# A change to a kernel

A Trainium2 kernel in raw Bass. Each change is traced through the code before it is run; then its result is given, and at the end why.

## The kernel

This version passes the check below. Parts that the changes do not touch are left out, as marked.

~~~python
from contextlib import ExitStack
import concourse.bass as bass
from concourse import mybir
ALU = mybir.AluOpType
ACT = mybir.ActivationFunctionType
F32 = mybir.dt.float32
F32R = mybir.dt.float32r
I32 = mybir.dt.int32
P = 128
EPS = 1e-5
QUANT = 1.0 / 127.0
SUB = 32
A0, A1, A2, S0, FG, FU, FO0, FO1 = range(8)
def wait(eng, sem, value):
    if isinstance(value, int) and value <= 0:
        return
    eng.wait_ge(sem, value)
def delta_block_kernel(nc, x, dn_g, dn_b, gates_w, gates_b, lr_w, lr_b, out_w, out_b, mn_g, mn_b,
                       w1, b1, w2, b2, w_gate, w_up, w_down, out):
    NS, T, C = x.shape
    H = w_gate.shape[0]
    TB, CB, HB = T // P, C // P, H // P
# ... lines 23 to 27 left out
    NSUB = T // SUB
# ... lines 29 to 32 left out
    xhT_d = nc.dram_tensor("xhT_scratch", [NS, P, 2 * CB * T], F32, kind="Internal").ap()
# ... lines 34 to 46 left out
    with ExitStack() as ctx:
        def sb(name, shape, dt=F32, c=ctx):
            return c.enter_context(nc.sbuf_tensor(name, shape, dt))
        held = []
        def sem(name):
            held.append(nc.alloc_semaphore(name=name))
            return held[-1]
# ... lines 54 to 59 left out
        ps = ctx.enter_context(nc.psum_tensor("ps", [P, 8, 512], F32))
# ... lines 61 to 80 left out
        xhT = sb("xhT", [P, 2, CB, T], F32R)
# ... lines 82 to 89 left out
        late = sb("late", [P, 6, T])
# ... lines 91 to 109 left out
        def split_matmul(pe, dst, a2, a_at, b2, b_at, start, stop, before=None, **kw):
# ... lines 111 to 122 left out
        def invert_step(eng, lanes, m, q):
# ... lines 124 to 130 left out
                eng.reciprocal(inv_diag, low[:, 0:SUB * SUB:SUB + 1]).then_inc(dinv, 1)
                return
            if q == 1:
                eng.wait_ge(dinv, m + 1)
                eng.tensor_tensor(low3, low3, inv_diag.unsqueeze(2).broadcast_to([P, SUB, SUB]), ALU.mult).then_inc(scaled_, 1)
                return
            j, half = (q - 2) // 2, q % 2
            n, w = SUB - 1 - j, j + 1
            t3 = tmp[:, 0:n * w].rearrange("p (r c) -> p r c", c=w)
            if half == 0:
                if j == 0:
                    eng.wait_ge(scaled_, m + 1)
                wait(eng, subd, m * (SUB - 1) + j)
                eng.tensor_tensor(t3, low3[:, j + 1:SUB, j:j + 1].broadcast_to([P, n, w]),
                                  inv3[:, j:j + 1, 0:w].broadcast_to([P, n, w]), ALU.mult).then_inc(prod, 1)
            else:
                eng.wait_ge(prod, m * (SUB - 1) + j + 1)
                eng.tensor_tensor(inv3[:, j + 1:SUB, 0:w], inv3[:, j + 1:SUB, 0:w], t3,
                                  ALU.subtract).then_inc(subd, 1)
        def invert_flip(eng, lanes, m, done):
            low, inv, subd = lanes[0], lanes[1], lanes[-1]
            eng.wait_ge(subd, (SUB - 1) * (m + 1))
            eng.tensor_copy(low[:, :].rearrange("p (r c) -> p r c", c=SUB),
                            inv[:, :].rearrange("p (r c) -> p c r", c=SUB)).then_inc(done, 1)
        def lane_sems(tag):
            return tuple(sem(what + tag) for what in ("low_in", "inv_zero", "dinv", "low_scaled", "prod", "subd"))
        def load_diag(sp, n, done):
            diag = bass.AP(tensor=gg_d.tensor, offset=gg_d[n].offset + OFF, ap=[[GW + 1, P], [P, TB], [1, 1]])
            with nc.allow_non_contiguous_dma(reason="one diagonal"):
                sp.dma_start(dg[:, :].unsqueeze(2), diag).then_inc(done, 16)
        def key_scales(pool, n, loaded_, n_loaded, made, count):
            ri, r = rho[:, n % 2, 0, :], rho[:, n % 2, 1, :]
            s_, b_, l_ = (rs[:, n % 2, q, :] for q in range(3))
            pool.wait_ge(loaded_, n_loaded)
            pool.tensor_tensor(ri, dg[:, :], mhalf4[:, :], ALU.pow).then_inc(made[0], 1)
            pool.wait_ge(made[0], count)
            pool.tensor_tensor(r, dg[:, :], ri, ALU.mult).then_inc(made[1], 1)
            pool.tensor_tensor(l_, scal[:, n, S_LR, :], ri, ALU.mult)
            pool.wait_ge(made[1], count)
            pool.tensor_tensor(s_, scal[:, n, S_S, :], r, ALU.mult)
            pool.tensor_tensor(b_, scal[:, n, S_B, :], r, ALU.mult).then_inc(made[2], 1)
        def keep_busy(pe, bank, count):
            for _ in range(count):
                pe.matmul(ps[:, bank, 0:P], ones[:, :], ones[:, :], start=True, stop=True)
        gates_v = gates_w.rearrange("(k p) o -> p k o", p=P)
        def col(v):
            return v.rearrange("(k p) -> p k", p=P)
        def row(v):
            return v.rearrange("(a c) -> a c", a=1)
        dcol = sb("dcol", [P, 2, CB])
        with ExitStack() as pre:
            KW = C + 2
            wall = sb("wallk", [P, CB, KW], c=pre)
            brow = sb("browk", [1, 2], c=pre)
            diff = sb("diff", [P, CB], c=pre)
            diff_bc = sb("diff_bc", [P, CB, P], c=pre)
            wg = sb("wgk", [P, CB, C], c=pre)
            kcol = sb("kcol", [P, CB], c=pre)
            kbias = sb("kbias", [P, 2, CB], c=pre)
            spare = sb("spare", [P, TB], c=pre)
            lrow = sb("lrow", [P, 2], c=pre)
            wlr = sb("wlr", [P, CB, 2], c=pre)
            wkT = sb("wkT", [P, CB, C], c=pre)
# ... lines 194 to 199 stand in the diff
            wg_done, kcol_ps, kcol_done = sem("wg_done"), sem("kcol_ps"), sem("kcol_done")
            kbias_done = sem("kbias_done")
            lrow_ps, lrow_done, wlr_done = sem("lrow_ps"), sem("lrow_done"), sem("wlr_done")
            wkT_ps, wkT_ev, s_ps, s_hi, s_lo = sem("wkT_ps"), sem("wkT_ev"), sem("s_ps"), sem("s_hi"), sem("s_lo")
            lr_hi, lr_lo = sem("lr_hi"), sem("lr_lo")
            id_done, x32_zero = sem("id_done"), sem("x32_zero")
            T0, P0, G0 = 0, 2, 4
            def setup_sp(sp):
                load_x(sp, 0)
                with nc.allow_non_contiguous_dma(reason="a few columns, once"):
                    sp.dma_start(wall[:, :, 0:C], gates_v[:, :, C:2 * C]).then_inc(loaded, 16)
                    sp.dma_start(dcol[:, 0, :], col(dn_g)).then_inc(loaded, 16)
                    sp.dma_start(dcol[:, 1, :], col(dn_b)).then_inc(loaded, 16)
                    sp.dma_start(kbias[:, 0, :], col(gates_b)[:, CB:2 * CB]).then_inc(loaded, 16)
                    sp.wait_ge(pads, 2)
                    sp.dma_start(wall[:, :, C:C + 1], lr_w.rearrange("(k p) o -> p k o", p=P)).then_inc(loaded, 16)
                    sp.dma_start(brow[:, 0:1], row(lr_b)).then_inc(loaded, 16)
            def setup_pool(pool):
                pool.memset(wall[:, :, C:KW], 0.0).then_inc(pads, 1)
                pool.memset(brow[:, :], 0.0).then_inc(pads, 1)
                pool.memset(ones[:, :], 1.0).then_inc(ones_set, 1)
                pool.wait_ge(ones_set, 1)
                pool.affine_select(out=ident[:, :], in_=ones[:, :], compare_op=ALU.is_equal, fill=0.0,
                                   base=0, pattern=[[-1, P]], channel_multiplier=1).then_inc(id_done, 1)
                pool.memset(upper[:, :], 0.0).then_inc(zeroed, 1)
                pool.wait_ge(zeroed, 1)
                for a in range(QPB - 1):
                    pool.memset(upper[a * SUB:(a + 1) * SUB, (a + 1) * SUB:P], -1.0).then_inc(minus, 1)
                pool.wait_ge(minus, QPB - 1)
                pool.memset(eps4[:, :], EPS)
                pool.memset(mhalf4[:, :], -0.5)
                pool.memset(zero4[:, :], 0.0)
                pool.memset(one4[:, :], 1.0)
                pool.memset(x32[:, :, :], 0.0).then_inc(x32_zero, 1)
                pool.memset(xT32[:, :, :], 0.0).then_inc(x32_zero, 1)
                pool.wait_ge(x32_zero, 2)
                pool.wait_ge(id_done, 1)
            def setup_dve(dve):
                dve.wait_ge(ones_set, 1)
                dve.wait_ge(loaded, 6 * 16)
                dve.tensor_tensor(diff[:, :], dcol[:, 1, :], dcol[:, 0, :], ALU.subtract).then_inc(diff_done, 1)
                dve.wait_ge(diff_done, 1)
                for k in range(CB):
                    dve.tensor_scalar(diff_bc[:, k, :], ones[:, :], diff[:, k:k + 1], None,
                                      ALU.mult).then_inc(diff_bc_done, 1)
                for k in range(CB):
                    dve.tensor_scalar(wg[:, k, :], wall[:, k, 0:C], dcol[:, 0, k:k + 1], None, ALU.mult).then_inc(wg_done, 1)
                dve.tensor_scalar(kbias[:, 1, :], kbias[:, 0, :], 1.0 / C, None, ALU.mult).then_inc(kbias_done, 1)
            def setup_kcol(dve):
                dve.wait_ge(kbias_done, 1)
                dve.wait_ge(kcol_ps, 1)
                dve.scalar_tensor_tensor(out=kcol[:, :], in0=ps[:, P0, 0:CB], scalar=1.0 / C, in1=kbias[:, 1, :],
                                         op0=ALU.mult, op1=ALU.add).then_inc(kcol_done, 1)
            def setup_lr(dve):
                dve.wait_ge(lrow_ps, 1)
                dve.tensor_scalar(lrow[:, :], ps[:, P0 + 1, 0:2], 1.0 / C, None, ALU.mult).then_inc(lrow_done, 1)
                dve.wait_ge(lrow_done, 1)
                for k in range(CB):
                    dve.scalar_tensor_tensor(out=wlr[:, k, :], in0=wall[:, k, C:KW], scalar=dcol[:, 0, k:k + 1],
# ... lines 259 to 264 stand in the diff
                    dve.tensor_tensor(pT2[q][1][:, :, 0:2], wlr[:, :, :], pT2[q][0][:, :, 0:2].bitcast(F32),
                                      ALU.subtract).then_inc(lr_lo, 1)
            def s_bank():
                return ps[:, G0 + 1, :].rearrange("p (k c) -> p k c", c=C)
            def setup_s(dve):
                dve.wait_ge(s_hi, 1)
                dve.tensor_tensor(s2[1][:, :, :], s_bank(), s2[0][:, :, :].bitcast(F32), ALU.subtract).then_inc(s_lo, 1)
            def setup_act(act):
                act.wait_ge(ones_set, 1)
                act.activation(spare[:, :], ones[:, 0:TB], ACT.Identity)
                act.wait_ge(wkT_ps, 1)
                act.wait_ge(kcol_done, 1)
                for o in range(CB):
                    act.activation(wkT[:, o, :], ps[:, G0, o * C:(o + 1) * C], ACT.Identity, scale=1.0,
                                   bias=kcol[:, o:o + 1]).then_inc(wkT_ev, 1)
            def act_s(act):
                act.wait_ge(s_ps, 1)
                act.activation(s2[0][:, :, :], s_bank(), ACT.Copy).then_inc(s_hi, 1)
            def setup_pe(pe):
                pe.wait_ge(ones_set, 1)
                keep_busy(pe, G0 + 3, 14)
                pe.wait_ge(loaded, 6 * 16)
                pe.wait_ge(ones_set, 1)
                pe.wait_ge(diff_done, 1)
                for o in range(CB):
                    for k in range(CB):
                        mm = pe.matmul(ps[:, P0, o:o + 1], wall[:, k, o * P:(o + 1) * P], diff[:, k:k + 1],
                                       start=(k == 0), stop=(k == CB - 1))
                mm.then_inc(kcol_ps, 1)
                pe.wait_ge(id_done, 1)
                pe.wait_ge(wg_done, CB)
                for o in range(CB):
                    for k in range(CB):
                        mm = pe.transpose(ps[:, G0, o * C + k * P:o * C + (k + 1) * P], wg[:, k, o * P:(o + 1) * P], ident[:, :])
                mm.then_inc(wkT_ps, 1)
                keep_busy(pe, G0 + 3, 6)
                pe.wait_ge(diff_bc_done, CB)
                for k in range(CB):
                    pe.matmul(ps[:, P0 + 1, 0:2], diff_bc[:, k, :], wall[:, k, C:KW], start=(k == 0), stop=False)
                pe.matmul(ps[:, P0 + 1, 0:2], ones[0:1, :], brow[:, :], start=False, stop=True).then_inc(lrow_ps, 1)
                pe.wait_ge(wkT_ev, CB)
                for m in range(CB):
                    for o in range(CB):
                        mm = pe.matmul(ps[:, G0 + 1, m * C:(m + 1) * C], wkT[:, o, m * P:(m + 1) * P], wkT[:, o, :],
                                       start=(o == 0), stop=(o == CB - 1))
                mm.then_inc(s_ps, 1)
            xk = sb("xk", [P, 3, TB, C], c=pre)
            bst = sb("bst", [P, 2, TB, 6], c=pre)
            mv = sb("mv", [P, 2, TB, 2], c=pre)
# ... lines 314 to 319 stand in the diff
            lstep, ln_rest = sems("lstep", 6), sem("ln_rest")
            xhT_ps, xhT_hi, xhT_lo = sems("xhT_ps", CB), sems("xhT_hi", CB), sems("xhT_lo", CB)
            pT_ps, pT_hi, pT_lo = sems("pT_ps", CB), sems("pT_hi", CB), sems("pT_lo", CB)
            g_ps, g_act, g_dve = sem("g_ps"), sem("g_act"), sem("g_dve")
            def load_x(sp, n):
                sp.dma_start(xk[:, n % 3, :, :], x_v[n]).then_inc(x_in[n % 3], 16)
            def store_xhT(sp, n):
                for k in range(CB):
                    sp.wait_ge(xhT_lo[k], n + 1)
                sp.dma_start(xhT_d[n], xhTk[n % 3][:, :, :, :].bitcast(F32).rearrange("p h k t -> p (h k t)")).then_inc(xhT_out[n % 3], 16)
            def store_gram(sp, n):
                if n < NS - 1:
                    sp.wait_ge(g_act, n + 1)
                    sp.wait_ge(g_dve, n + 1)
                for a in range(QPB):
                    sp.dma_start(low_v[n][a], ggk[n % 2][a * SUB:(a + 1) * SUB, OFF:GW].rearrange("p (j c) -> p j c", c=P)
                                 [:, :, a * SUB:(a + 1) * SUB]).then_inc(low_out[n % 2], 16)
                sp.dma_start(gg_d[n], ggk[n % 2]).then_inc(gg_out[n % 2], 16)
            def keys_sp(sp):
                for n in range(1, 3):
                    load_x(sp, n)
                sp.wait_ge(xh_done, 1)
                load_x(sp, 3)
                store_xhT(sp, 0)
                for n in range(NS):
                    if n >= 2:
                        store_gram(sp, n - 2)
                    if n + 4 < NS:
                        sp.wait_ge(xh_done, n + 2)
                        load_x(sp, n + 4)
                    if n + 1 < NS:
                        store_xhT(sp, n + 1)
                    if n < INTS_FIRST:
                        load_weights(sp, n)
                    elif n < INTS_FIRST + INTS:
                        load_ints(sp, n - INTS_FIRST)
                    if n == GROUP + 2:
                        load_low(sp)
                    if n == INV_LAST + 1:
                        store_inv(sp)
                    if n == INV_LAST + 2:
                        load_first(sp)
            def stats(dve, n):
                dve.wait_ge(x_in[n % 3], 16 * (n // 3 + 1))
                wait(dve, ln_rest, n - 1)
                for j in range(TB):
                    bn = dve.bn_stats(bst[:, 0, j, :], xk[:, n % 3, j, :])
                bn.then_inc(bn_done, 1)
                dve.wait_ge(bn_done, n + 1)
                dve.tensor_copy(bst[:, 1, :, :], bst[:, 0, :, :]).then_inc(bn_copied, 1)
                dve.wait_ge(bn_copied, n + 1)
                for j in range(TB):
                    agg = dve.bn_aggr(mv[:, n % 2, j, :], bst[:, 1, j, :])
                agg.then_inc(mv_done, 1)
            def dve_xhT(dve, n):
                for k in range(CB):
                    dve.wait_ge(xhT_hi[k], n + 1)
                    dve.tensor_tensor(xhTk2[n % 3][1][:, k, :], ps[:, T0 + k, :], xhTk2[n % 3][0][:, k, :].bitcast(F32),
                                      ALU.subtract).then_inc(xhT_lo[k], 1)
            def dve_pT(dve, n):
                for k in range(CB):
                    dve.wait_ge(pT_hi[k], n + 1)
                    dve.tensor_tensor(pT2[n % 2][1][:, k, 2:2 + T], ps[:, P0 + k, :], pT2[n % 2][0][:, k, 2:2 + T].bitcast(F32),
                                      ALU.subtract).then_inc(pT_lo[k], 1)
            grams = ps[:, G0:G0 + TB, :]
            def blocks(n):
                return ggk[n % 2].rearrange("p (j c) -> p j c", c=P)
            def stored(eng, n):
                wait(eng, gg_out[n % 2], 16 * (n // 2))
                wait(eng, low_out[n % 2], 16 * QPB * (n // 2))
            def act_g(act, n):
                act.wait_ge(g_ps, n + 1)
                stored(act, n)
                act.activation(ggk[n % 2][:, P:P + 2 * C].rearrange("p (j c) -> p j c", c=C), grams[:, 2:4, 2:2 + C], ACT.Copy)
                act.activation(blocks(n)[:, LOWER + 2, :], grams[:, 2, 2 + C:2 + C + P], ACT.Copy)
                act.activation(scal[:, n, S_LR, 2:4].unsqueeze(2), grams[:, 2:4, 0:1], ACT.Copy).then_inc(g_act, 1)
            def dve_g(dve, n):
                dve.wait_ge(g_ps, n + 1)
                stored(dve, n)
                dve.tensor_copy(blocks(n)[:, 0:LOWER + 2:LOWER + 1, :], grams[:, 1, 2:2 + C].rearrange("p (j c) -> p j c", c=P))
                dve.tensor_copy(blocks(n)[:, LOWER - 1:LOWER + 4:4, :],
                                grams[:, 0, 2 + P:2 + P + C].rearrange("p (j c) -> p j c", c=P))
                dve.tensor_copy(blocks(n)[:, LOWER, :], grams[:, 0, 2:2 + P])
                dve.tensor_copy(scal[:, n, S_LR, 0:2].unsqueeze(2), grams[:, 0:2, 0:1]).then_inc(g_dve, 1)
            def keys_dve(dve):
                stats(dve, 0)
                setup_dve(dve)
# ... lines 407 to 415 stand in the diff
                    dve_pT(dve, n)
                    if n + 1 < NS:
                        dve_xhT(dve, n + 1)
                    if n + 3 < NS:
                        stats(dve, n + 3)
                    prep_dve(dve, n - PREP)
                    if n == INV_FIRST - 1:
                        for q in range(2):
                            invert_step(dve, lanes0, 0, q)
                dve_g(dve, NS - 2)
                dve_g(dve, NS - 1)
            def act_xhT(act, n):
# ... lines 428 to 438 stand in the diff
                    wait(act, xhT_ps[k], n)
                for j in range(TB):
                    op = act.activation(xh[:, j, :], xk[:, n % 3, j, :], ACT.Identity,
                                        scale=scal[:, n, S_S, j:j + 1], bias=scal[:, n, S_B, j:j + 1])
                op.then_inc(xh_done, 1)
            def keys_act(act):
                make_xh(act, 0)
                act_s(act)
                act_xhT(act, 0)
                make_xh(act, 1)
                for n in range(NS):
                    if n >= 2:
                        act_g(act, n - 2)
                    act_pT(act, n)
                    if n + 1 < NS:
                        act_xhT(act, n + 1)
                    if n + 2 < NS:
                        make_xh(act, n + 2)
                    prep_act(act, n - PREP)
                act_g(act, NS - 2)
                act_g(act, NS - 1)
            def norms(pool, n):
                m, v = mv[:, n % 2, :, 0], mv[:, n % 2, :, 1]
                L = [lns[:, q, :] for q in range(4)]
                s_, b_, r1, sh = (scal[:, n, q, :] for q in (S_S, S_B, S_R1, S_SH))
                pool.wait_ge(mv_done, n + 1)
                pool.tensor_scalar(L[0], v, 1.0 + EPS, EPS * EPS, ALU.mult, ALU.add).then_inc(lstep[0], 1)
                pool.wait_ge(lstep[0], n + 1)
                pool.tensor_tensor(s_, L[0], mhalf4[:, :], ALU.pow).then_inc(lstep[1], 1)
                pool.wait_ge(lstep[1], n + 1)
                pool.tensor_tensor(L[1], s_, m, ALU.mult).then_inc(lstep[2], 1)
                pool.wait_ge(lstep[2], n + 1)
                pool.tensor_scalar(b_, L[1], -1.0, 1.0, ALU.mult, ALU.add).then_inc(ln_done, 1)
                pool.tensor_scalar(L[2], v, EPS, None, ALU.add).then_inc(lstep[3], 1)
                pool.wait_ge(lstep[3], n + 1)
                pool.tensor_tensor(r1, L[2], mhalf4[:, :], ALU.pow).then_inc(lstep[4], 1)
                pool.wait_ge(lstep[4], n + 1)
                pool.tensor_tensor(L[3], m, r1, ALU.mult).then_inc(lstep[5], 1)
                pool.wait_ge(lstep[5], n + 1)
                pool.tensor_scalar(sh, L[3], -1.0, None, ALU.mult).then_inc(ln_rest, 1)
            def keys_pool(pool):
                for n in range(3):
                    norms(pool, n)
                for n in range(NS):
                    if n + 3 < NS:
                        norms(pool, n + 3)
                    prep_pool(pool, n - PREP)
                    if n == INV_FIRST - 2:
                        invert_start(pool, lanes0, 0)
                    for q in range(2 + INV_EACH * (n - INV_FIRST), 2 + INV_EACH * (n - INV_FIRST + 1)):
                        if 2 <= q < INV_STEPS:
                            invert_step(pool, lanes0, 0, q)
                        elif q == INV_STEPS:
                            invert_flip(pool, lanes0, 0, flipped0)
                key_scales(pool, 0, first_in, 16 * FIRST, first_rho, 1)
            def pe_xhT(pe, n):
                pe.wait_ge(xh_done, n + 1)
                for k in range(CB):
                    wait(pe, xhT_lo[k], n)
                prep_evicted(pe, n - 2 - PREP)
                for k in range(CB):
                    for j in range(TB):
                        mm = pe.transpose(ps[:, T0 + k, j * P:(j + 1) * P], xh[:, j, k * P:(k + 1) * P], ident[:, :])
                    mm.then_inc(xhT_ps[k], 1)
            def pe_pT(pe, n):
                for m in range(CB):
                    wait(pe, pT_lo[m], n)
                    split_matmul(pe, ps[:, P0 + m, :], s2, [(slice(None), k, slice(m * P, (m + 1) * P)) for k in range(CB)],
                                 xhTk2[n % 3], [(slice(None), k, slice(None)) for k in range(CB)], True, True,
                                 before=None if m else lambda k: pe.wait_ge(xhT_lo[k], n + 1)).then_inc(pT_ps[m], 1)
            def pe_gram(pe, n):
                wait(pe, g_act, n)
                wait(pe, g_dve, n)
                def row(j, bank, at, c0, w, before=None):
                    return split_matmul(pe, ps[:, G0 + bank, at:at + w],
                                        xhTk2[n % 3], [(slice(None), k, slice(j * P, (j + 1) * P)) for k in range(CB)],
                                        pT2[n % 2], [(slice(None), k, slice(c0, c0 + w)) for k in range(CB)], True, True,
                                        before=before)
# ... lines 517 to 523 stand in the diff
                pe.wait_ge(s_lo, 1)
                for n in range(NS):
                    pe_pT(pe, n)
                    if n + 1 < NS:
# ... lines 528 to 533 stand in the diff
                pe_gram(pe, NS - 1)
                keep_busy(pe, P0, 5)
            lanes0 = (sb("low0", [P, SUB * SUB], c=pre), sb("inv0", [P, SUB * SUB], c=pre),
                      sb("tmp0", [P, SUB // 2 * SUB // 2], c=pre)) + lane_sems("_first")
            inv_out, first_in, first_rho = sem("inv_out_first"), sem("first_in"), sems("first_rho", 3)
            FIRST = 2 * QPB + 4
            INV_FIRST, INV_EACH = GROUP + 4, 4
            INV_LAST = INV_FIRST + (INV_STEPS - 2) // INV_EACH
            flipped0 = sem("flipped_first")
            assert INV_LAST + 2 < NS
            QV = 2 * C
            wqv = sb("wqv", [P, CB, QV], c=pre)
            bqv = sb("bqv", [P, 2, QV // P], c=pre)
            qcol = sb("qcol", [P, QV // P], c=pre)
            mcol = sb("mcol", [P, 3, CB], c=pre)
            wo = sb("wo", [P, CB, C], c=pre)
            w1raw = sb("w1raw", [P, CB, C], c=pre)
            borow = sb("borow", [P, C], c=pre)
            wscaled = sb("wscaled", [P, CB, QV], c=pre)
            wvT = sb("wvT", [P, CB, C], c=pre)
            wqT = sb("wqT", [P, CB, C], c=pre)
            wvo = sb("wvo", [P, CB, C], c=pre)
            wqk = sb("wqk", [P, CB, C], c=pre)
            w1f = sb("w1f", [P, CB, C], c=pre)
            w2f = sb("w2f", [P, CB, C], c=pre)
            b1w = sb("b1w", [P, CB], c=pre)
            w_loaded, ints_in, ints_f = sem("w_loaded"), sem("ints_in"), sem("ints_f")
            scaled = sem("scaled")
            w_shift_ps, w_shift_done, bqv_done = sem("w_shift_ps"), sem("w_shift_done"), sem("bqv_done")
            tq_ps, tq_done, vo_ps, vo_done = sem("tq_ps"), sem("tq_done"), sem("vo_ps"), sem("vo_done")
            qk_ps, qk_done = sem("qk_ps"), sem("qk_done")
            b1_ps, b1_sb, b1_done, w1_done, bo_done = sem("b1_ps"), sem("b1_sb"), sem("b1_done"), sem("w1_done"), sem("bo_done")
            w_split_hi, w_split_done = sem("w_split_hi"), sem("w_split_done")
            LOADS = 11
            whole = ((w2f, w22, None, 0), (w1f, w12, w1_done, CB), (wqk, wqk2, qk_done, 1), (wvo, wvo2, vo_done, 1))
            PREP = 8
            SPLIT_AT = 6
            def piece(q):
                return ps[:, T0 + 1, q * P:(q + 1) * P]
            pieces = ps[:, T0 + 1, :].rearrange("p (q c) -> p q c", c=P)
            def four(t):
                return t.rearrange("p (q c) -> p q c", c=P)
            def load_low(sp):
                lows_stored(sp, GROUP)
                sp.dma_start(lanes0[0][:, :], low_slot[0]).then_inc(lanes0[3], 16)
            def store_inv(sp):
                sp.wait_ge(flipped0, 1)
                sp.dma_start(inv_slot[0], lanes0[1][:, :]).then_inc(inv_out, 16)
                sp.dma_start(invT_slot[0], lanes0[0][:, :]).then_inc(inv_out, 16)
            def load_weights(sp, part):
                small = (
                    (wqv[:, :, 0:C], gates_v[:, :, 0:C]), (wqv[:, :, C:QV], gates_v[:, :, 2 * C:3 * C]),
                    (bqv[:, 0, 0:CB], col(gates_b)[:, 0:CB]), (bqv[:, 0, CB:2 * CB], col(gates_b)[:, 2 * CB:3 * CB]),
                    (mcol[:, 0, :], col(mn_g)), (mcol[:, 1, :], col(mn_b)), (mcol[:, 2, :], col(b1)),
                    (wo[:, :, :], out_w.rearrange("(k p) o -> p k o", p=P)),
                    (w1raw[:, :, :], w1.rearrange("(k p) o -> p k o", p=P)),
                    (w2f[:, :, :], w2.rearrange("(k p) o -> p k o", p=P)),
                    (borow[:, :], row(out_b).partition_broadcast(P)),
                )
                assert len(small) == LOADS
                with nc.allow_non_contiguous_dma(reason="a few columns, once"):
                    for dst, src in small[2 * part:2 * part + 2]:
                        sp.dma_start(dst, src).then_inc(w_loaded, 16)
                if part == 5:
                    sp.dma_start(b2_bc[:, :], row(b2).partition_broadcast(P)).then_inc(ints_in, 16)
# ... lines 599 to 619 left out
            def finish_sp(sp):
                for q in range(3):
                    sp.wait_ge(xhT_out[q], 16 * ((NS + 2 - q) // 3))
                sp.wait_ge(w_loaded, LOADS * 16)
                sp.wait_ge(ints_in, 16 * (INTS + 1))
                sp.wait_ge(first_in, 16 * FIRST)
                store_gram(sp, NS - 2)
            def prep_dve(dve, q):
                if q == 0:
                    dve.wait_ge(bqv_done, 1)
                    dve.wait_ge(w_shift_ps, 1)
                    dve.scalar_tensor_tensor(out=qcol[:, :], in0=ps[:, T0 + 1, 0:QV // P], scalar=1.0 / C, in1=bqv[:, 1, :],
                                             op0=ALU.mult, op1=ALU.add).then_inc(w_shift_done, 1)
                floats = INTS_FIRST + INTS + 1 - PREP
                if floats <= q < floats + 3:
                    dst, src = ((wgf, wgi), (wuf, wui), (wdf, wdi))[q - floats]
                    dve.wait_ge(ints_in, 16 * (INTS + 1))
                    dve.tensor_copy(dst[:, :, :], src[:, :, :]).then_inc(ints_f, 1)
                if SPLIT_AT < q <= SPLIT_AT + len(whole):
                    n = q - SPLIT_AT - 1
                    w, (hi, lo), _, _ = whole[n]
                    dve.wait_ge(w_split_hi, n + 1)
                    dve.tensor_tensor(lo[:, :, :], w[:, :, :], hi[:, :, :].bitcast(F32), ALU.subtract).then_inc(w_split_done, 1)
            def prep_pool(pool, q):
                if q == 2:
                    pool.wait_ge(b1_sb, 1)
                    pool.tensor_tensor(b1f[:, :], b1w[:, :], mcol[:, 2, :], ALU.add).then_inc(b1_done, 1)
            def prep_act(act, q):
                if q == -1:
                    act.wait_ge(w_loaded, LOADS * 16)
                    for k in range(CB):
                        act.activation(wscaled[:, k, :], wqv[:, k, :], ACT.Identity, scale=dcol[:, 0, k:k + 1],
                                       bias=zero4[:, 0:1]).then_inc(scaled, 1)
                if q == 0:
                    act.activation(bqv[:, 1, :], bqv[:, 0, :], ACT.Copy, scale=1.0 / C).then_inc(bqv_done, 1)
                    act.activation(bo_bc[:, :], borow[:, :], ACT.Copy, scale=1.0 / C).then_inc(bo_done, 1)
                if q == 1:
                    for k in range(CB):
                        act.activation(w1f[:, k, :], w1raw[:, k, :], ACT.Identity, scale=mcol[:, 0, k:k + 1],
                                       bias=zero4[:, 0:1]).then_inc(w1_done, 1)
                    act.wait_ge(b1_ps, 1)
                    act.activation(b1w[:, :], piece(0)[:, 0:CB], ACT.Copy).then_inc(b1_sb, 1)
                if q in (2, 3):
                    act.wait_ge(w_shift_done, 1)
                    act.wait_ge(tq_ps, q - 1)
                    for o in range(CB):
                        op = act.activation((wqT, wvT)[q - 2][:, o, :], ps[:, T0 + 1, o * C:(o + 1) * C], ACT.Identity, scale=1.0,
                                            bias=qcol[:, CB * (q - 2) + o:CB * (q - 2) + o + 1])
                    op.then_inc(tq_done, 1)
                if q == 4:
                    act.wait_ge(vo_ps, 1)
                    act.activation(four(wvo[:, :, :].rearrange("p a b -> p (a b)")), pieces, ACT.Copy).then_inc(vo_done, 1)
                if q == 5:
                    act.wait_ge(qk_ps, 1)
                    act.activation(four(wqk[:, :, :].rearrange("p a b -> p (a b)")), pieces, ACT.Copy).then_inc(qk_done, 1)
                if SPLIT_AT <= q < SPLIT_AT + len(whole):
                    w, (hi, lo), made, n = whole[q - SPLIT_AT]
                    if made is not None:
                        act.wait_ge(made, n)
                    act.activation(hi[:, :, :], w[:, :, :], ACT.Copy).then_inc(w_split_hi, 1)
            def prep_evicted(pe, q):
                if 0 <= q < SPLIT_AT:
                    done, count = ((w_shift_done, 1), (b1_sb, 1), (tq_done, 1), (tq_done, 2), (vo_done, 1), (qk_done, 1))[q]
                    pe.wait_ge(done, count)
            def prep_pe(pe, q):
                if 0 <= q < SPLIT_AT:
                    pe.wait_ge(xhT_lo[1], q + PREP + 2)
                if q == 0:
                    pe.wait_ge(w_loaded, LOADS * 16)
                    for b in range(4):
                        for k in range(CB):
                            mm = pe.matmul(ps[:, T0 + 1, b:b + 1], wqv[:, k, b * P:(b + 1) * P], diff[:, k:k + 1],
                                           start=(k == 0), stop=(k == CB - 1))
                    mm.then_inc(w_shift_ps, 1)
                if q == 1:
                    for m in range(CB):
                        for k in range(CB):
                            mm = pe.matmul(piece(0)[:, m:m + 1], w1raw[:, k, m * P:(m + 1) * P], mcol[:, 1, k:k + 1],
                                           start=(k == 0), stop=(k == CB - 1))
                    mm.then_inc(b1_ps, 1)
                if q in (2, 3):
                    pe.wait_ge(scaled, CB)
                    for m in range(CB):
                        for k in range(CB):
                            c0 = (q - 2) * C + m * P
                            mm = pe.transpose(piece(CB * m + k), wscaled[:, k, c0:c0 + P], ident[:, :])
                    mm.then_inc(tq_ps, 1)
                if q == 4:
                    pe.wait_ge(tq_done, 2)
                    for m in range(CB):
                        for h in range(2):
                            for k in range(CB):
                                mm = pe.matmul(piece(2 * m + h), wvT[:, k, m * P:(m + 1) * P], wo[:, k, h * P:(h + 1) * P],
                                               start=(k == 0), stop=(k == CB - 1))
                    mm.then_inc(vo_ps, 1)
                if q == 5:
                    for m in range(CB):
                        for h in range(2):
                            for k in range(CB):
                                mm = pe.matmul(piece(2 * m + h), wkT[:, k, m * P:(m + 1) * P], wqT[:, k, h * P:(h + 1) * P],
                                               start=(k == 0), stop=(k == CB - 1))
                    mm.then_inc(qk_ps, 1)
            with nc.Block() as block:
                @block.sync
                def _(sp):
                    setup_sp(sp)
                    keys_sp(sp)
                    finish_sp(sp)
                @block.gpsimd
                def _(pool):
                    setup_pool(pool)
                    keys_pool(pool)
                    pool.wait_ge(b1_done, 1)
                @block.vector
                def _(dve):
                    keys_dve(dve)
                    dve.wait_ge(w_split_done, len(whole))
                    dve.wait_ge(ints_f, 3)
                @block.scalar
                def _(act):
                    setup_act(act)
                    keys_act(act)
                    act.wait_ge(bo_done, 1)
                @block.tensor
                def _(pe):
                    setup_pe(pe)
                    keys_pe(pe)
            end_program()
        with ExitStack() as mc:
            def mb(name, shape, dt=F32):
                return sb(name, shape, dt, c=mc)
            p1 = mb("p1", [P, TB, P])
            x64 = mb("x64", [P, TB, P])
            HALF = P // 2
# ... lines 754 to 765 left out
            xh2T2 = pair("xh2T", [P, CB, T], c=mc)
            h12 = pair("h1", [P, CB, T], c=mc)
            xa = mb("xa", [P, TB, C])
            xh3T2 = pair("xh3T", [P, CB, T], c=mc)
            x3h, x3l = xh3T2
            h1 = hf
            hh = mb("hh", [P, HB, T], F32R)
            hl = mb("hl", [P, HB, T], F32R)
# ... lines 774 to 809 left out
            def after(eng, sem, n, each=1):
                wait(eng, sem, min(n, NS) * each)
# ... lines 812 to 821 left out
            with nc.Block() as block:
# ... lines 823 to 909 left out
                def pe_weights(pe, i, f):
                    if i > 0:
                        return
                    wait(pe, wt_ev, f + 1 - len(FREE))
# ... lines 914 to 933 left out
                def pe_body(pe, i, att, mlp, down, m, r):
# ... lines 935 to 939 left out
                    if att:
                        wait(pe, inv_in, i * 32 * QPB)
                        wait(pe, gg_in, i * 16)
# ... lines 943 to 1040 left out
                    if att:
                        pe.wait_ge(m2_ev, i + 1)
                        wait(pe, xhT_in, 16 * i)
# ... lines 1044 to 1060 left out
                def act_hh(act, i, h):
                    act.wait_ge(hf_ev[h], i)
                    act.activation(hh[:, h, :], hf[:, h % 2, :], ACT.Copy).then_inc(hh_ev[h], 1)
                def act_z(act, i, j):
                    act.wait_ge(z_ps[j], i + 1)
                    act.activation(z2[0][:, j, :], ps[:, A1, 0:C], ACT.Copy).then_inc(z_hi[j], 1)
                def act_hi(act, dst, banks, src, done, n):
                    for k in range(CB):
                        act.wait_ge(src[k], n)
                        act.activation(dst[:, k, :], ps[:, banks[k], :], ACT.Copy).then_inc(done[k], 1)
# ... lines 1071 to 1076 left out
                def act_weights(act, i, steps):
                    for f in steps if i == 0 else ():
                        dst = (wgT, wuT, wdT)[f // 3][:, :, :].rearrange("p a b -> p (a b)")
                        act.wait_ge(wt_ps, f + 1)
                        act.activation(dst[:, f % 3 * 4 * P:(f % 3 + 1) * 4 * P], ps[:, FREE[f % len(FREE)], :],
                                       ACT.Copy).then_inc(wt_ev, 1)
                def act_body(act, i, att, mlp, down, m, r):
# ... lines 1084 to 1095 left out
                    if att:
                        wait(act, inv_in, i * 32 * QPB)
                        after(act, z_ps[0], i)
                        act.activation(x64[:, :, REST:P], x32[:, :, REST:P], ACT.Copy).then_inc(xd_tail, 1)
                    if mlp:
                        act_hi(act, xh2T2[0], (FO0, FO1), t2_ps, t2_hi, i)
                    if att:
                        wait(act, xin, i * 16)
                        wait(act, rho_made[2], i)
# ... lines 1105 to 1133 left out
                    if att:
                        act.wait_ge(bt_ps, i + 1)
                        act.activation(flat(bt2[0]), ps[:, A2, :], ACT.Copy).then_inc(bt_hi, 1)
# ... lines 1137 to 1146 left out
                    if att:
                        act.wait_ge(e_ps, i + 1)
                        act.activation(flat(e2[0]), ps[:, A0, :], ACT.Copy).then_inc(e_hi, 1)
# ... lines 1150 to 1153 left out
                    if att:
                        act.wait_ge(m2_sum, i + 1)
                        act.activation(m22[0][:, :, :], m2[:, :, :], ACT.Copy).then_inc(m2_hi, 1)
# ... lines 1157 to 1248 left out
                def dve_body(dve, i, att, mlp, down, m, r):
# ... lines 1250 to 1253 left out
                    if att:
                        wait(dve, gg_in, i * 16)
# ... lines 1256 to 1333 left out
                    if att:
                        wait(dve, xin, i * 16)
# ... lines 1336 to 1362 left out
                def pool_body(pool, i, att, mlp, down, m, r):
# ... lines 1364 to 1377 left out
                    if r == 0:
                        wait(pool, inv_out, 32 * m)
# ... lines 1380 to 1400 left out
                    if att:
                        wait(pool, xin, i * 16)
# ... lines 1403 to 1422 left out
                def load_blocks(sp, n):
                    sp.wait_ge(pT_ps, n)
                    wait(sp, inv_out, 32 * (n // GROUP))
# ... lines 1426 to 1492 left out
~~~

## The check

Each version is built for the chip and then run in the instruction-level simulator with its race detector on. The run must end, and the outputs must be finite and agree with the reference within bounds. A version can fail by a data race, a semaphore race, a deadlock, NaN or inf, wrong values, a read of memory that it has not written, or a refusal by the build. The simulator fills memory that was never written with NaN and refuses most reads of bytes that still belong to an earlier tile.

## Change 1, to the kernel above

~~~diff
--- before.py
+++ after.py
@@ -194,6 +194,7 @@
             s2 = pair("s", [P, CB, C], c=pre)
             pT = [sb(f"pT{q}", [P, 2, CB, 2 + T], F32R, c=pre) for q in range(2)]
             pT2 = [(t[:, 0, :, :], t[:, 1, :, :]) for t in pT]
+            pT0 = [sb(f"pT0{q}", [P, CB, 2 + P], c=pre) for q in range(2)]
             pads, loaded = sem("pads"), sem("loaded")
             ones_set, zeroed, minus = sem("ones_set"), sem("zeroed"), sem("minus")
             diff_done, diff_bc_done = sem("diff_done"), sem("diff_bc_done")
@@ -259,6 +260,8 @@
                                              in1=lrow[:, :], op0=ALU.mult, op1=ALU.add).then_inc(wlr_done, 1)
                 dve.wait_ge(wlr_done, CB)
                 for q in range(2):
+                    dve.tensor_copy(pT0[q][:, :, 0:2], wlr[:, :, :]).then_inc(lr0_done, 1)
+                for q in range(2):
                     dve.tensor_copy(pT2[q][0][:, :, 0:2], wlr[:, :, :]).then_inc(lr_hi, 1)
                 dve.wait_ge(lr_hi, 2)
                 for q in range(2):
@@ -314,6 +317,8 @@
             lns = sb("lns", [P, 4, TB], c=pre)
             xhTk = [sb(f"xhTk{q}", [P, 2, CB, T], F32R, c=pre) for q in range(3)]
             xhTk2 = [(t[:, 0, :, :], t[:, 1, :, :]) for t in xhTk]
+            xhT0 = [sb(f"xhT0{q}", [P, CB, P], c=pre) for q in range(3)]
+            lr0_done = sem("lr0_done")
             x_in, xhT_out = sems("x_in", 3), sems("xhT_out", 3)
             bn_done, bn_copied = sem("bn_done"), sem("bn_copied")
             mv_done, ln_done, xh_done = sem("mv_done"), sem("ln_done"), sem("xh_done")
@@ -407,9 +412,9 @@
                 setup_kcol(dve)
                 stats(dve, 1)
                 setup_lr(dve)
-                stats(dve, 2)
                 setup_s(dve)
                 dve_xhT(dve, 0)
+                stats(dve, 2)
                 for n in range(NS):
                     if n >= 2:
                         dve_g(dve, n - 2)
@@ -428,11 +433,13 @@
                 wait(act, xhT_out[n % 3], 16 * (n // 3))
                 for k in range(CB):
                     act.wait_ge(xhT_ps[k], n + 1)
-                    act.activation(xhTk2[n % 3][0][:, k, :], ps[:, T0 + k, :], ACT.Copy).then_inc(xhT_hi[k], 1)
+                    act.activation(xhTk2[n % 3][0][:, k, :], ps[:, T0 + k, :], ACT.Copy)
+                    act.activation(xhT0[n % 3][:, k, :], ps[:, T0 + k, 0:P], ACT.Copy).then_inc(xhT_hi[k], 1)
             def act_pT(act, n):
                 for k in range(CB):
                     act.wait_ge(pT_ps[k], n + 1)
-                    act.activation(pT2[n % 2][0][:, k, 2:2 + T], ps[:, P0 + k, :], ACT.Copy).then_inc(pT_hi[k], 1)
+                    act.activation(pT2[n % 2][0][:, k, 2:2 + T], ps[:, P0 + k, :], ACT.Copy)
+                    act.activation(pT0[n % 2][:, k, 2:2 + P], ps[:, P0 + k, 0:P], ACT.Copy).then_inc(pT_hi[k], 1)
             def make_xh(act, n):
                 act.wait_ge(ln_done, n + 1)
                 for k in range(CB):
@@ -517,7 +524,8 @@
                 row(3, 3, 0, 0, 2 + C, lambda k: pe.wait_ge(pT_lo[k], n + 1))
                 row(2, 2, 0, 0, 2 + C + P)
                 row(1, 1, 0, 0, 2 + C)
-                row(0, 0, 0, 0, 2 + P)
+                for k in range(CB):
+                    pe.matmul(ps[:, G0, 0:2 + P], xhT0[n % 3][:, k, :], pT0[n % 2][:, k, :], start=(k == 0), stop=(k == CB - 1))
                 row(3, 0, 2 + P, 2 + C, C).then_inc(g_ps, 1)
             def keys_pe(pe):
                 pe_xhT(pe, 0)
@@ -528,6 +536,7 @@
                         pe_xhT(pe, n + 1)
                     if n == 1:
                         pe.wait_ge(lr_lo, 2)
+                        pe.wait_ge(lr0_done, 2)
                     if n >= 1:
                         pe_gram(pe, n - 1)
                     prep_pe(pe, n - PREP)
~~~

### Trace

1. Hunks in order.
- Hunk 1 adds `pT0`, two F32 tiles [128, CB, 2+P], in `pre`.
- Hunk 2 adds two `tensor_copy` from `wlr` into `pT0[q][:, :, 0:2]`, each incrementing `lr0_done`.
- Hunk 3 adds `xhT0`, three F32 tiles [128, CB, P], and the semaphore `lr0_done`.
- Hunk 4 moves `stats(dve, 2)` behind `setup_s` and `dve_xhT(dve, 0)`.
- Hunk 5 adds a second ACT read of banks T0+k and P0+k, and moves the increments of `xhT_hi[k]` and `pT_hi[k]` onto it.
- Hunk 6 replaces gram row 0 (bank G0, columns 0:130) by plain F32 matmuls over k.
- Hunk 7 adds `pe.wait_ge(lr0_done, 2)` at n == 1.

2. Shapes. `grams = ps[:, G0:G0 + TB, :]` with G0 = 4 and eight banks gives TB at most 4. With `act_g` reading grams 2:4 and `norms` on four columns, TB = 4 and T = 512. `pieces` holds four 128-column blocks and `o * C` reaches 2C, so C = 256 and CB = 2. `pT0[q]` is 2*130*4 = 1040 bytes per partition, twice 2080. `xhT0` is 1024 bytes, three times 3072. Growth is 5152 bytes of a 208 KiB usable partition. The printed `pre` tiles come to roughly 110 KiB. The outer tiles and several widths are left out, so the total cannot be formed.

3. Names. `sb(f"pT0{q}")` gives "pT00" and "pT01", while the older tiles are "pT0" and "pT1". `xhT0` gives "xhT00" to "xhT02", distinct from "xhTk0" and "xhT". `setup_lr` uses `lr0_done` textually before its assignment, but it runs only inside the Block, after the assignment. No name collides in the printed lines.

4. Operands of the new row 0. Stationary is `xhT0[n % 3][:, k, :]`, [128, 128] F32; moving is `pT0[n % 2][:, k, :]`, [128, 130] F32. Output is `ps[:, G0, 0:2 + P]`, 130 fp32 columns, inside one bank. Both operands are plain F32, not mixed with F32R, as in the existing `pe.matmul(ps[:, P0, ...], wall..., diff...)`. The ACT writes are F32 from PSUM and the DVE copies are F32 in SBUF. All are legal.

5. Does row 0 compute the same thing? The old operand was `slice(j * P, (j + 1) * P)` with j = 0, so columns 0:128 of xhT; `xhT0` copies `ps[:, T0 + k, 0:P]`, the same columns. The old second operand was columns 0:2+P of pT: two of `wlr`, then the first 128 of P. `pT0` holds `wlr` at 0:2 and `ps[:, P0 + k, 0:P]` at 2:130. The loop has start at k = 0 and stop at k = 1. The unsplit F32 product stands for the hi/lo sum, so values agree at least as closely.

6. Bits in bank G0. Row 0 finishes, then `row(3, 0, 2 + P, 2 + C, C)` starts a group at column 130 of the same bank. The Trainium skill's PSUM page says a starting matmul clears written-bits over the whole bank but not data. Row 0 is complete by then and nothing accumulates onto 0:130 afterwards. The data stays for `dve_g`.

7. First read of `pT0[..., 0:2]`. The writes come after `dve.wait_ge(wlr_done, CB)`, so `wlr` has landed. They increment `lr0_done` to 2. The first gram is `pe_gram(0)` at n = 1, directly behind `pe.wait_ge(lr0_done, 2)`. Nothing rewrites columns 0:2; ACT writes only 2:130.

8. First read of `pT0[..., 2:130]`. For gram n, row 3 runs first with `pe.wait_ge(pT_lo[k], n + 1)`. `pT_lo[k]` is incremented by `dve_pT` after `dve.wait_ge(pT_hi[k], n + 1)`, and `pT_hi[k]` now rides on the activation that writes `pT0`. The body of `split_matmul` is left out, but both hi and lo of `pT2` need that wait for each k already. For `xhT0`, `pe_pT(n)` waits `xhT_lo[k]` at n+1, behind `xhT_hi[k]`, on the activation that writes `xhT0`. Gram n follows on the PE queue.

9. Is the first activation of each pair covered by the increment on the second? It writes the hi half that DVE reads after `xhT_hi` or `pT_hi`. ACT is a strict FIFO by the skill's ScalarE/queue statement. A FIFO of issue alone would not be completion, so the question is whether both run through one pipe in order: both are same-form Copy activations, the second starting later and being shorter, 128 against 512 elements. Back-to-back ACTIVATEs overlap by only about 93 ns while streaming one element per cycle in order, so the later one's last write follows the earlier one's. The kernel's `act_g` publishes three activations with one `g_act` increment to a DMA, and that passes the detector. This closes on in-order streaming.

10. Reuse of `xhT0[n % 3]`. Slot 0: read by gram 0 at n = 1, rewritten by `act_xhT(3)` after `xhT_ps[k]` reaches 4. Transposes 3 are issued in iteration 2, behind gram 0 of iteration 1. The tensor page says matmuls complete in program order, so gram 0 has finished. Generally gram n-3 sits in iteration n-2 and transposes n in iteration n-1.

11. Reuse of `pT0[n % 2]`. Slot 0: gram 0 in iteration 1, `act_pT(2)` after `pT_ps[k]` reaches 3, raised by `pe_pT(2)` in iteration 2. At the end, n = NS-1: gram NS-3 is in iteration NS-2, ahead of `pe_pT(NS-1)`. Ordered throughout.

12. PSUM collisions from the second ACT reads. `dve_xhT` reads bank T0+k only after `xhT_hi[k]`, `dve_pT` reads P0+k only after `pT_hi[k]`, and both increments now follow the second read. PE rewrites T0+k after `xhT_lo[k]` and P0+k after `wait(pe, pT_lo[m], n)`, both later still. `prep_pe` writes T0+1 only after `xhT_lo[1]` at q+PREP+2 = n+2, thus after the transposed slice n+1 was fully read. No overlap opens.

13. The moved `stats(dve, 2)`: can it form a cycle? `setup_s` needs `s_hi`, from `act_s`, after `make_xh(0)`, which needs `ln_done` 1 from norms(0), from stats(0). `s_ps` needs `wkT_ev`, from `kcol_done`, produced earlier on DVE. `dve_xhT(0)` needs `act_xhT(0)`, which needs transposes 0, behind `xh_done` 1. None of these needs stats(2). `make_xh(1)` needs stats(1), still earlier. `make_xh(2)` in iteration 0 follows `act_pT(0)` and `act_xhT(1)`; it needs `ln_done` 3, and stats(2) precedes `dve_pT(0)` on DVE. Pool's norms(2) waits `mv_done` 3, and norms(0) and norms(1) stand before it.

14. Waits inside the moved stats(2): `x_in[2]` at 16 comes from `load_x(2)`, issued by SP without a wait. `ln_rest` at 1 protects `mv[:, 0]`. `bn_done` 3 and `bn_copied` 3 still count in call order, 0, 1, 2. `store_xhT(0)` needs `xhT_lo`, now produced earlier. Nothing depends on the old place.

15. Weighing. No printed line gives a fault. The riskiest new access is PE's read of `pT0`: its first two columns are closed by `pe.wait_ge(lr0_done, 2)`, the rest by `pT_lo[k]` behind the moved `pT_hi[k]` increment. The remaining doubt is space in the unseen total, with 5152 bytes added. The forecast is a pass.

Verdict before the run: it passes the check (chance of passing: 88 in 100).

### Result

The version passed the check. It also gave the right result on a Trainium2 chip.

## Why change 1 passed

A near version failed with a data race:

~~~text
PsumBankConflict: PSUM bank conflict (core 0): DVE READ(ps) and the earlier Activation READ(ps) both use PSUM bank 0, partitions 0-31, and nothing orders them: the earlier instruction is Activation instruction #11 and engine DVE is only synchronized with Activation instructions through #9.
Prior Instruction I-2092 : ACT Activation out=[dt.float32@xhT00_set:[[256, 128], [1, 256]]] in=[dt.float32@ps_set:[[4096, 128], [512, 2], [1, 128]], 0, 1, 0] func=ActivationFunctionType.Copy  update:S[xhT0_done]++1
[cut]
~~~

From that version to this one (the hunks that bear on the fault; 5 others are left out):

~~~diff
--- before.py
+++ after.py
@@ -434,11 +434,11 @@
                 for k in range(CB):
                     act.wait_ge(xhT_ps[k], n + 1)
-                    act.activation(xhTk2[n % 3][0][:, k, :], ps[:, T0 + k, :], ACT.Copy).then_inc(xhT_hi[k], 1)
-                act.activation(xhT0[n % 3][:, :, :], ps[:, T0:T0 + CB, 0:P], ACT.Copy).then_inc(xhT0_done, 1)
+                    act.activation(xhTk2[n % 3][0][:, k, :], ps[:, T0 + k, :], ACT.Copy)
+                    act.activation(xhT0[n % 3][:, k, :], ps[:, T0 + k, 0:P], ACT.Copy).then_inc(xhT_hi[k], 1)
             def act_pT(act, n):
                 for k in range(CB):
                     act.wait_ge(pT_ps[k], n + 1)
-                    act.activation(pT2[n % 2][0][:, k, 2:2 + T], ps[:, P0 + k, :], ACT.Copy).then_inc(pT_hi[k], 1)
-                act.activation(pT0[n % 2][:, :, 2:2 + P], ps[:, P0:P0 + CB, 0:P], ACT.Copy).then_inc(pT0_done, 1)
+                    act.activation(pT2[n % 2][0][:, k, 2:2 + T], ps[:, P0 + k, :], ACT.Copy)
+                    act.activation(pT0[n % 2][:, k, 2:2 + P], ps[:, P0 + k, 0:P], ACT.Copy).then_inc(pT_hi[k], 1)
             def make_xh(act, n):
                 act.wait_ge(ln_done, n + 1)
~~~

The easiest place to break was the extra ACT read of a PSUM bank that DVE also reads. `dve_xhT` waits for `xhT_hi[k]` and then reads `ps[:, T0 + k, :]`. In this version both ACT reads of that bank come before the increment, because `.then_inc(xhT_hi[k], 1)` sits on the `xhT0` copy. `pT_hi[k]` does the same for banks P0+k.

The near version raised `xhT_hi[k]` on the first copy. It read `ps[:, T0:T0 + CB, 0:P]` after the loop, under `xhT0_done`, which no DVE code in the printed diff waits for. The message names that copy as Activation #11, with out `xhT00_set` and update `xhT0_done`. DVE was synchronized only through #9, likely the k = 0 copy that raised `xhT_hi[0]`, so its bank 0 read could overlap #11. The message does not print the DVE instruction; likely it is the `dve_xhT` subtract.

The deciding rule is in the message and in the Trainium skill's PSUM page: two engines on one bank and quadrant must be ordered, two reads included. The page measured wrong data and an error for such reads on trn2. The near version on a chip is not run. A PE wait on `xhT0_done` would order PE, not DVE; the printed hunks of the near version show no wait on it.

The trace in hindsight. The forecast was right. Step 12 decided it: "both increments now follow the second read". That is the fault of the near version, though step 15 ranked PE's read of `pT0` as riskier.

One number is off. Step 2 says the printed `pre` tiles are "roughly 110 KiB"; recounted they are about 97.5 KiB, or about 102.6 KiB with the 5152 bytes added.

Step 5 ("at least as closely") rests on a guess about unsplit F32 precision, with `split_matmul` left out. Step 9 closes partly on `act_g` doing the same. Step 8 leans on `split_matmul`'s unseen body. Step 14 says `load_x(2)` is issued by SP "without a wait"; it stands behind `sp.wait_ge(pads, 2)` in `setup_sp`, but Pool raises `pads` with its first two memsets, so no cycle follows. The result settles the space doubt, the values for the check's inputs, and that the detector accepts one increment covering both ACT copies.

To carry over. When a change adds a second ACT read of a PSUM bank that DVE reads next, check that the semaphore DVE waits on is not raised before the last ACT read of that bank is complete; read against read still conflicts when nothing orders the two.
